# Two-layer graph network with attention, expert mixture and a gated recurrence

A Trainium2 kernel in raw Bass, and a series of changes to it. Each change is traced through the code, then its result is given.

The kernel runs five engine programs that only semaphores order: SP and ACT load the inputs, PE does matmuls and transposes, ACT the table functions, DVE the elementwise work and Pool the sums of exponentials. Layer 0 is masked attention followed by a mixture of experts; layer 1 is graph attention followed by a recurrence over all N = 2048 rows. In the recurrence, PE accumulates three gates in banks 0 to 2 or 3 to 5, alternating every HALF = 64 steps and preparing the idle three banks ahead. ACT puts the second gate's Tanh into column 0 of bank 6 or 7 by the parity of t, and DVE forms h1, h2, c_ and hc, counting each so that the next step can start. States pass through the 128-column ring_h, keep_half moves them to HH, and PE transposes HH so that DVE can add X.

## The inputs

The reference program's inputs, by name, type and shape:

~~~text
x: float32 [2048, 128]
adj: int32 [2048, 2048]
L0_gnn_Wq: float32 [128, 128]
L0_gnn_Wk: float32 [128, 128]
L0_ffn_W1: float32 [128, 512]
L0_ffn_b1: float32 [512]
L0_ffn_Wg: float32 [512, 8]
L0_ffn_bg: float32 [8]
L0_ffn_Wd: float32 [8, 512, 128]
L0_ffn_bd: float32 [8, 128]
L1_gnn_W_fc: float32 [128, 128]
L1_gnn_b_fc: float32 [128]
L1_gnn_w_att: float32 [256]
L1_gnn_b_att: float32 []
L1_ffn_U_i: float32 [128, 128]
L1_ffn_V_i: float32 [128, 128]
L1_ffn_b_i: float32 [128]
L1_ffn_U_f: float32 [128, 128]
L1_ffn_V_f: float32 [128, 128]
L1_ffn_b_f: float32 [128]
L1_ffn_U_c: float32 [128, 128]
L1_ffn_V_c: float32 [128, 128]
L1_ffn_b_c: float32 [128]
L1_ffn_U_o: float32 [128, 128]
L1_ffn_V_o: float32 [128, 128]
L1_ffn_b_o: float32 [128]
~~~

## The kernel

This version passes the check below. Parts that the changes do not touch are left out, as marked.

~~~python
from contextlib import ExitStack
import concourse.bass as bass
from concourse import mybir
from concourse.alu_op_type import AluOpType as ALU
FP32 = mybir.dt.float32
BF16 = mybir.dt.bfloat16
FP16 = mybir.dt.float16
INT32 = mybir.dt.int32
ACT = mybir.ActivationFunctionType
AX = mybir.AxisListType
P = 128
BIG = 1.0e30
LN_EPS = 1e-5
COS_EPS = 1e-4
SCALE_H = 2.0 ** 8
FP16_MAX = 65504.0
SCALE_QK = 2.0 ** 6
class Chain:
    def __init__(self, engine, semaphore, base=0):
        self.engine, self.semaphore, self.base, self.count = engine, semaphore, base, 0
    def step(self, instruction):
        instruction.then_inc(self.semaphore, 1)
        self.count += 1
        self.engine.wait_ge(self.semaphore, self.base + self.count)
def build_program(nc, a, out):
    x_d, adj_d = a["x"], a["adj"]
    N = x_d.shape[0]
    NT = N // P
    CH = 512
    NCH = N // CH
    TPC = CH // P
    HID = a["L0_ffn_W1"].shape[1]
    KB = HID // P
    NE = a["L0_ffn_Wg"].shape[1]
    STEPS = 128
    HALF = STEPS // 2
    NGATE = 3
    NRING = 4
    PADDS = NT - 2
    with ExitStack() as ctx:
        def sb(name, shape, dtype=FP32):
            return ctx.enter_context(nc.sbuf_tensor(name, shape, dtype))
        def sem(name):
            return ctx.enter_context(nc.semaphore(name))
        X = sb("X", [P, NT, P])
        F = sb("F", [P, NT, P])
        FT = sb("FT", [P, N + HALF])
        MASK = sb("MASK", [P, NT, N], BF16)
        MASKT = sb("MASKT", [P, NT, N], BF16)
# ... lines 50 to 53 left out
        WT = sb("WT", [P, 2, P])
# ... lines 55 to 79 left out
        WORK = 10752
        work = sb("work", [P, WORK])
        def region(at, words, pattern=None, **sizes):
            view = work[:, at:at + words]
            return view.rearrange(pattern, **sizes) if pattern else view
        QKT = [region(w * N, N).bitcast(FP16).rearrange("p (w n) -> p w n", w=2) for w in range(2)]
        adj_rows = [work[:, 2 * N + s * N:3 * N + s * N].bitcast(INT32) for s in range(2)]
        QK = region(4 * N, 2 * CH, "p (t w d) -> p t w d", t=TPC, w=2)
        Wraw = region(4 * N + 2 * CH, 2 * P, "p (w d) -> p w d", w=2)
        RING = 3 * N + CH
        arg = [FT[:, CH * k:CH * (k + 1)] for k in range(NRING)]
        E = [region(RING + CH * k, CH) for k in range(NRING)]
# ... lines 92 to 94 left out
        HT = [region(0, KB * CH, "p (k n) -> p k n", k=KB),
              F[:].rearrange("p t d -> p (t d)").rearrange("p (k n) -> p k n", k=KB)]
        Wd = region(N, KB * NE * P, "p (k e c) -> p k e c", k=KB, e=NE)
        YB = region(3 * N, NE * P, "p (e c) -> p e c", e=NE)
        YW = region(3 * N + NE * P, NE * P, "p (e c) -> p e c", e=NE)
# ... lines 100 to 107 left out
        HH = region(0, N + HALF)
        SMALL = N + HALF + STEPS
# ... lines 110 to 115 left out
        U = mask_words[:, 0:NGATE * P].rearrange("p (g d) -> p g d", g=NGATE)
        V = mask_words[:, NGATE * P:2 * NGATE * P].rearrange("p (g d) -> p g d", g=NGATE)
# ... lines 118 to 121 left out
        VH_AT = 4 * NGATE * P + NGATE * 3 * P // 2
        Vhalf = mask_words[:, VH_AT:VH_AT + NGATE * P // 2].bitcast(FP16).rearrange("p (g d) -> p g d", g=NGATE)
        psum = ctx.enter_context(nc.psum_tensor("psum", [P, 8, CH], FP32))
        def bank(k):
            return psum[:, k, :]
        def bank_rows(k):
            return psum[:, k, :].rearrange("p (t d) -> p t d", d=P)
# ... lines 129 to 163 left out
        def _(sp):
            sp.dma_start(X[:], x_d.rearrange("(t p) d -> p t d", p=P)).then_inc(x_loaded, 16)
            for pair, base in (("Wq", 0), ("Wk", 1)):
                sp.dma_start(Wraw[:, base, :], a[f"L0_gnn_{pair}"]).then_inc(wqk_loaded, 16)
            adj_pairs = adj_d.rearrange("(b s p) n -> b s p n", s=2, p=P)
            with sp.Fori(0, NT // 2) as b:
                for s in range(2):
                    sp.wait_ge(mask_rows, 2 * b + s + 1)
                    sp.dma_start(adj_rows[s], adj_pairs[bass.ds(b, 1), s, :, :].rearrange("b p n -> p (b n)")).then_inc(adj_loaded[s], 16)
            sp.wait_ge(g[0]["rows_added"], NCH + 1)
            for k in range(KB):
                sp.dma_start(Wd[:, k, :, :], a["L0_ffn_Wd"][:, k * P:(k + 1) * P, :].rearrange("e p c -> p e c")).then_inc(wd_loaded, 16)
            sp.dma_start(bd, a["L0_ffn_bd"].rearrange("(o e) c -> o e c", o=1).to_broadcast([P, NE, P])).then_inc(wd_loaded, 16)
            sp.wait_ge(mask_free, NT)
            for k, name in enumerate(("i", "c", "o")):
                sp.dma_start(U[:, k, :], a[f"L1_ffn_U_{name}"]).then_inc(rec_loaded, 16)
                sp.dma_start(V[:, k, :], a[f"L1_ffn_V_{name}"]).then_inc(rec_loaded, 16)
                sp.dma_start(gate_bias[:, k, :], a[f"L1_ffn_b_{name}"].rearrange("(o d) -> o d", o=1)).then_inc(rec_loaded, 16)
            out_chunks = out.rearrange("(c t p) d -> c p t d", p=P, t=TPC)
            for c in range(NCH):
                sp.wait_ge(result_ready, c + 1)
                sp.dma_start(out_chunks[c], result[:, c, :, :]).then_inc(stored, 16)
            sp.wait_ge(stored, 16 * NCH)
        @block.gpsimd
        def _(pool):
            pool.memset(identity[:], 1.0).then_inc(zeroed, 1)
            pool.memset(identity_b[:], 1.0).then_inc(zeroed, 1)
            pool.memset(ones[:], 1.0).then_inc(constants, 1)
            for e in range(NE):
                pool.memset(rank[:, e:e + 1], float(NE - e)).then_inc(constants, 1)
            pool.wait_ge(zeroed, 2)
            for m in (identity, identity_b):
                pool.affine_select(out=m[:], in_=m[:], compare_op=ALU.is_equal, fill=0.0, base=0,
                                   pattern=[[-1, P]], channel_multiplier=1).then_inc(constants, 1)
            def sum_exps(s):
                with pool.Fori(0, NCH) as c:
                    for j in range(1, NT - 1):
                        pool.wait_ge(s["e_ready"], c * NT + j + 1)
                        if j == 1:
                            pool.wait_ge(s["e_summed"], c + 1)
                        else:
                            pool.wait_ge(s["e_added"], c * PADDS + j - 1)
                        pool.tensor_tensor(esum, E[0] if j == 1 else esum, E[j % NRING], ALU.add).then_inc(s["e_added"], 1)
            sum_exps(g[0])
            pool.wait_ge(h2_taken, NCH)
            pool.wait_ge(gat_loaded, 80)
            pool.tensor_tensor(product[0], H2, watt[:, 0, :].unsqueeze(1).to_broadcast([P, NT, P]), ALU.mult).then_inc(src_product, 1)
            sum_exps(g[1])
        @block.tensor
        def _(pe):
            pe.wait_ge(constants, NE + 3)
            pe.wait_ge(wqk_loaded, 32)
            for w in range(2):
                last = nc.tensor.transpose(bank_rows(0)[:, w, :], Wraw[:, w, :], identity[:])
            last.then_inc(wt_transposed, 1)
            pe.wait_ge(wt_copied, 1)
            def transpose_rows(n, chunks, b0=0):
                for c in chunks:
                    pe.wait_ge(f_ready, n * NCH + c + 1)
                    if c >= 2:
                        pe.wait_ge(ft_copied, n * NCH + c - 1)
                    for t in range(TPC):
                        last = nc.tensor.transpose(bank_rows(b0 + c % 2)[:, t, :], F[:, TPC * c + t, :], identity[:])
                    last.then_inc(ft_transposed, 1)
            transpose_rows(0, range(NCH))
            pe.wait_ge(ft_copied, NCH)
            def transpose_mask(it):
                b0 = 4 * (it % 2)
                pe.wait_ge(mask_rows, it + 3)
                pe.wait_ge(mask_copied, it + 1)
                into = psum[:, b0:b0 + 2, :].rearrange("p b n -> p (b n)").bitcast(BF16)
                for j in range(NT):
                    last = nc.tensor.transpose(
                        into[:, j * P:(j + 1) * P],
                        MASK[:, it, j * P:(j + 1) * P], identity_b[:])
                last.then_inc(mask_transposed, 1)
            for c in range(NCH):
                pe.wait_ge(qk_scaled, c + 1)
                for t in range(TPC):
                    last = nc.tensor.matmul(psum[:, 2 + t // 2, (t % 2) * 2 * P:(t % 2 + 1) * 2 * P],
                                            FT[:, (TPC * c + t) * P:(TPC * c + t + 1) * P],
                                            WT[:].rearrange("p w d -> p (w d)"), start=True, stop=True)
                last.then_inc(qk_ready, 1)
                for it in range(max(c * TPC - 2, 0), c * TPC + 2):
# ... lines 248 to 251 left out
                for w in range(2):
                    for t in range(TPC):
                        last = nc.tensor.transpose(bank_rows(6 + w)[:, t, :], QK[:, t, w, :], identity[:])
                last.then_inc(qk_transposed, 1)
            transpose_mask(NT - 2)
# ... lines 257 to 260 left out
            def row_sums(s, c):
                pe.wait_ge(s["e_summed"], c + 2)
                pe.wait_ge(s["rows_added"], c + 1)
                for t in range(TPC):
                    last = nc.tensor.matmul(bank(5)[:, t:t + 1], esum_all[:, t * P:(t + 1) * P], ones[:, 0:1],
                                            start=True, stop=True)
                last.then_inc(s["den_ready"], 1)
            def rows_back(s, c):
                pe.wait_ge(s["ot_copied"], c + 1)
                for t in range(TPC):
                    last = nc.tensor.transpose(bank_rows(6)[:, t, :], OTs[:, t * P:(t + 1) * P], identity[:])
                last.then_inc(s["rows_ready"], 1)
            def attend(s, c, values, first, ahead):
                for j in range(NT):
                    ahead(j)
                    if j == 3 and not first:
                        row_sums(s, c - 1)
                    if j == 5 and not first:
                        rows_back(s, c - 1)
                    pe.wait_ge(s["e_ready"], c * NT + j + 1)
                    if j == 0 and not first:
                        pe.wait_ge(s["ot_copied"], c)
                    nc.tensor.matmul(bank(4), values[:, j, :], E[j % NRING], start=j == 0,
                                     stop=j == NT - 1).then_inc(s["e_used"], 1)
            s = g[0]
            def score(c, j):
                pe.wait_ge(s["arg_ready"], c * NT + j + 1)
                for q_part, k_part in ((0, 1), (1, 0), (0, 0)):
                    last = nc.tensor.matmul(bank(j % NRING), QKT[q_part][:, 0, j * P:(j + 1) * P],
                                            QKT[k_part][:, 1, bass.ds(c * CH, CH)],
                                            start=q_part < k_part, stop=q_part == k_part)
                last.then_inc(s["s_ready"], 1)
            def scores_ahead(c, last_chunk=False):
                def ahead(j):
                    if j + 2 < NT:
                        score(c, j + 2)
                    elif not last_chunk:
                        score(c + 1, j + 2 - NT)
                return ahead
            score(0, 0)
            score(0, 1)
            attend(s, 0, F, True, scores_ahead(0))
            with pe.Fori(1, NCH - 1) as c:
                attend(s, c, F, False, scores_ahead(c))
            attend(s, NCH - 1, F, False, scores_ahead(NCH - 1, last_chunk=True))
            row_sums(s, NCH - 1)
            rows_back(s, NCH - 1)
            def hidden(c):
                for k in range(KB):
                    pe.wait_ge(ht_gelu, c * KB + k + 1)
                    nc.tensor.matmul(bank(6 + k % 2), W1[:, k * P:(k + 1) * P], FT[:, c * CH:(c + 1) * CH],
                                     start=True, stop=True).then_inc(ht_ready, 1)
            transpose_rows(1, range(NCH))
            pe.wait_ge(ffn_loaded, 64)
# ... lines 315 to 317 left out
            for c in range(NCH):
                for t in range(TPC):
                    pe.wait_ge(y_taken, c * TPC + t + 1)
                    b0 = 3 * (t % 2)
                    for k in range(KB):
                        if t == 0:
                            pe.wait_ge(ht_gelu, c * KB + k + 3)
                        lhsT = HT[c % 2][:, k, t * P:(t + 1) * P]
                        nc.tensor.matmul(bank(b0 + 2)[:, 0:NE], lhsT, Wg[:, k, :], start=k == 0, stop=k == KB - 1)
                        for half in range(2):
                            last = nc.tensor.matmul(
                                bank(b0 + half), lhsT,
                                Wd[:, k, half * NE // 2:(half + 1) * NE // 2, :].rearrange("p e c -> p (e c)"),
                                start=k == 0, stop=k == KB - 1)
                    last.then_inc(y_ready, 1)
                    if t == 1 and c + 1 < NCH:
                        hidden(c + 1)
            pe.wait_ge(y_taken, NT + 2)
            transpose_rows(2, range(2))
            pe.wait_ge(gat_loaded, 80)
            for c in range(NCH):
# ... lines 339 to 341 left out
                for t in range(TPC):
                    i = TPC * c + t
                    last = nc.tensor.matmul(bank_rows(2 + c % 2)[:, t, :], FT[:, i * P:(i + 1) * P], Wfc[:],
                                            start=True, stop=True)
                last.then_inc(h2_ready, 1)
                if c < 2:
                    transpose_rows(2, (c + 2,))
            pe.wait_ge(h2_taken, NCH)
            for c in range(NCH):
                pe.wait_ge(sdiag_ready, c + 1)
                nc.tensor.matmul(bank(4 + c), ones[:], dst_diag[:, c * TPC:(c + 1) * TPC, :].rearrange("p t d -> p (t d)"),
                                 start=True, stop=True).then_inc(srow_ready, 1)
            for t in range(NT):
                last = nc.tensor.matmul(bank(0)[:, 0:P], ones[:], H2[:, t, :], start=t == 0, stop=t == NT - 1)
            last.then_inc(mean_ready, 1)
            pe.wait_ge(srow_copied, NCH)
            s = g[1]
            def shift_row(c):
                pe.wait_ge(s["diag_ready"], c + 1)
                nc.tensor.matmul(psum[:, bass.ds(c, 1), :].rearrange("p o n -> p (o n)"), ones[:],
                                 diag.rearrange("p t d -> p (t d)"), start=True, stop=True).then_inc(s["shift_row_ready"], 1)
            def shift_ahead(c):
                def ahead(j):
                    if j == NT - 2:
                        shift_row(c + 1)
                return ahead
            shift_row(0)
            attend(s, 0, H2, True, shift_ahead(0))
            with pe.Fori(1, NCH - 1) as c:
                attend(s, c, H2, False, shift_ahead(c))
            attend(s, NCH - 1, H2, False, lambda j: None)
            row_sums(s, NCH - 1)
            rows_back(s, NCH - 1)
            transpose_rows(3, range(2), b0=6)
            def gate_biases(k, gate):
                nc.tensor.matmul(bank(NGATE * k + gate)[:, 0:HALF], gate_bias[:, gate, :], ones[0:1, 0:HALF],
                                 start=True, stop=False, skip_group_check=True)
            def gate_inputs(k, gate, at):
                nc.tensor.matmul(bank(NGATE * k + gate)[:, 0:HALF], U[:, gate, :], FT[:, at:at + HALF],
                                 start=False, stop=False, skip_group_check=True)
            pe.wait_ge(rec_loaded, 16 * 3 * NGATE)
            pe.wait_ge(ft_copied, 3 * NCH + 1)
            for gate in range(NGATE):
                gate_biases(0, gate)
                gate_inputs(0, gate, 0)
            transpose_rows(3, range(2, NCH), b0=6)
            pe.wait_ge(ft_copied, 4 * NCH)
            pe.wait_ge(rec_start, 1)
            for t in range(N):
                    k, col, q = t // HALF % 2, t % HALF, t % 2
                    def upper(gate, *parts):
                        for part in parts:
                            nc.tensor.matmul(bank(NGATE * k + gate)[:, col:col + 1], Vparts[:, gate, part, :], h1[:, q:q + 1],
                                             start=False, stop=False, skip_group_check=True)
                    def lower(gate, summed):
                        nc.tensor.matmul(bank(NGATE * k + gate)[:, col:col + 1], Vhalf[:, gate, :], h2[:, q:q + 1],
                                         start=False, stop=True, skip_group_check=True).then_inc(summed, 1)
                    pe.wait_ge(h1_ready, t + 1)
                    upper(0, 2, 1, 0)
                    upper(1, 2, 1, 0)
                    upper(2, 2)
                    pe.wait_ge(h2_part_ready, t + 1)
                    lower(0, i_summed)
                    lower(1, g_summed)
                    upper(2, 1, 0)
                    lower(2, o_summed)
                    if t - col + HALF < N and col in (2, 4, 6):
                        gate_biases(1 - k, col // 2 - 1)
                    if t - col + HALF < N and col in (3, 5, 7):
                        gate_inputs(1 - k, col // 2 - 1, t - col + HALF)
            pe.wait_ge(hh_ready, N // HALF + 1)
            for c in range(NCH):
                if c >= 2:
                    pe.wait_ge(result_ready, c - 1)
                for t in range(TPC):
                    at = HALF + (TPC * c + t) * P
                    last = nc.tensor.transpose(bank_rows(c % 2)[:, t, :], HH[:, at:at + P], identity[:])
                last.then_inc(out_transposed, 1)
        @block.scalar
        def _(act):
            act.dma_start(W1[:], a["L0_ffn_W1"]).then_inc(ffn_loaded, 16)
            act.dma_start(b1[:], a["L0_ffn_b1"].rearrange("(k p) -> p k", p=P),
                          allow_slow_non_contiguous=True).then_inc(ffn_loaded, 16)
            act.dma_start(Wg[:], a["L0_ffn_Wg"].rearrange("(k p) e -> p k e", p=P)).then_inc(ffn_loaded, 16)
            act.dma_start(bg[:], a["L0_ffn_bg"].rearrange("(o e) -> o e", o=1).to_broadcast([P, NE])).then_inc(ffn_loaded, 16)
            act.dma_start(Wfc[:], a["L1_gnn_W_fc"]).then_inc(gat_loaded, 16)
            act.dma_start(bfc[:], a["L1_gnn_b_fc"].rearrange("(o d) -> o d", o=1).to_broadcast([P, P])).then_inc(gat_loaded, 16)
            for w in range(2):
                act.dma_start(watt[:, w, :], a["L1_gnn_w_att"].rearrange("(w o d) -> w o d", w=2, o=1)[w].to_broadcast([P, P])).then_inc(gat_loaded, 16)
            act.dma_start(batt[:], a["L1_gnn_b_att"].rearrange("(o d) -> o d", o=1).to_broadcast([P, 1])).then_inc(gat_loaded, 16)
            roots = [0]
            def root(n):
                roots[0] += 1
                act.wait_ge(var_ready, roots[0])
                nc.scalar.activation(std[:, 0:n], var[:, 0:n], ACT.Sqrt).then_inc(std_ready, 1)
            def copy_ft(n, b0=0):
                for c in range(NCH):
                    act.wait_ge(ft_transposed, n * NCH + c + 1)
                    nc.scalar.copy(FT[:, c * CH:(c + 1) * CH], bank(b0 + c % 2)).then_inc(ft_copied, 1)
            act.wait_ge(wt_transposed, 1)
            nc.scalar.copy(WT[:].rearrange("p w d -> p (w d)"), bank(0)[:, 0:2 * P]).then_inc(wt_copied, 1)
            root(NT)
            copy_ft(0)
            act.sem_inc(mask_copied, 2)
            act.sem_inc(upper_ready, 1)
            def copy_mask(c, m):
                it, b0 = c * TPC + m, 4 * (m % 2)
                act.wait_ge(mask_transposed, it + 1)
                nc.scalar.copy(MASKT[:, :, bass.ds(it * P, P)],
                               psum[:, b0:b0 + 2, :].rearrange("p b n -> p (b n)").bitcast(BF16)
                               .rearrange("p (j i) -> p j i", i=P)).then_inc(mask_copied, 1)
            def norms(c, first):
                act.wait_ge(qk_ready, c + 1)
                act.wait_ge(qk_transposed, c + 1)
                nc.scalar.activation(QK.rearrange("p t w d -> p (t w d)"), psum[:, 2:4, :].rearrange("p b n -> p (b n)"),
                                     ACT.Square).then_inc(qk_squared, 1)
                if not first:
                    copy_mask(c, -2)
                    copy_mask(c, -1)
# ... lines 461 to 465 left out
                nc.scalar.copy(QKT[0][:, :, bass.ds(c * CH, CH)], psum[:, 6:8, :]).then_inc(upper_ready, 1)
            norms(0, True)
            with act.Fori(1, NCH) as c:
                norms(c, False)
            copy_mask(NCH, -2)
            copy_mask(NCH, -1)
            def copy_output(s, c):
                act.wait_ge(s["e_used"], c * NT + NT)
                act.wait_ge(s["rows_ready"], c + 1)
                nc.scalar.copy(OTs, bank(4)).then_inc(s["ot_copied"], 1)
            def exps(s, scale):
                def chunk(c, first):
                    for j in range(NT):
                        act.wait_ge(s["arg_ready"], c * NT + j + 1 + NRING)
                        if j >= NRING or not first:
                            back = j - NRING
                            if back == -1:
# ... lines 483 to 488 left out
                        nc.scalar.activation(E[j % NRING], arg[j % NRING], ACT.Exp, scale=scale).then_inc(s["e_ready"], 1)
                        if j == 0 and not first:
                            copy_output(s, c - 1)
                chunk(0, True)
                with act.Fori(1, NCH) as c:
                    chunk(c, False)
# ... lines 495 to 502 left out
            def gelus(c):
                nc.scalar.preload_act_table(ACT.Gelu)
                if c >= 2:
                    act.wait_ge(y_ready, (c - 1) * TPC)
                for k in range(KB):
                    act.wait_ge(ht_ready, c * KB + k + 1)
                    nc.scalar.activation(HT[c % 2][:, k, :], bank(6 + k % 2), ACT.Gelu, bias=b1[:, k:k + 1]).then_inc(ht_gelu, 1)
                nc.scalar.preload_act_table(ACT.Exp)
            gelus(0)
            for c in range(NCH):
                for t in range(TPC):
                    if t == 1 and c + 1 < NCH:
                        gelus(c + 1)
                    act.wait_ge(lg_ready, c * TPC + t + 1)
                    nc.scalar.activation(ex[:], lg[:], ACT.Exp, bias=nmx[:], accum_out=se[:]).then_inc(ex_ready, 1)
            root(NT)
            nc.scalar.preload_act_table(ACT.Exp)
            copy_ft(2)
            for c in range(NCH):
                act.wait_ge(srow_ready, c + 1)
                nc.scalar.copy(s_row[:, c * CH:(c + 1) * CH], bank(4 + c)).then_inc(srow_copied, 1)
            exps(g[1], 1.0)
            root(NT)
            nc.scalar.preload_act_table(ACT.Sigmoid)
            copy_ft(3, b0=6)
            for t in range(N):
                    k, col, q = t // HALF % 2, t % HALF, slice(t % 2, t % 2 + 1)
                    act.wait_ge(i_summed, t + 1)
                    nc.scalar.activation(sig_i[:, q], bank(NGATE * k)[:, col:col + 1], ACT.Sigmoid).then_inc(i_ready, 1)
                    act.wait_ge(g_summed, t + 1)
                    nc.scalar.activation(bank(6 + t % 2)[:, 0:1], bank(NGATE * k + 1)[:, col:col + 1], ACT.Tanh).then_inc(g_ready, 1)
                    act.wait_ge(o_summed, t + 1)
                    nc.scalar.activation(sig_o[:, q], bank(NGATE * k + 2)[:, col:col + 1], ACT.Sigmoid).then_inc(o_ready, 1)
                    act.wait_ge(g_ready, t + 1)
                    act.wait_ge(hc_ready, t + 1)
                    nc.scalar.activation(tanh_c[:, q], bank(6 + t % 2)[:, 0:1], ACT.Tanh,
                                         bias=hc[:, q], scale=sig_i[:, q]).then_inc(tanh_ready, 1)
        @block.vector
        def _(dve):
            v = nc.vector
            chain = Chain(dve, dve_chain)
            roots = [0]
            def inverse_root(link, n, gain=1.0):
                link.step(v.reciprocal(rstd[:, 0:n], std[:, 0:n]))
                link.step(v.tensor_tensor(newton[:, 0:n], rstd[:, 0:n], rstd[:, 0:n], ALU.mult))
                link.step(v.tensor_tensor(newton[:, 0:n], newton[:, 0:n], var[:, 0:n], ALU.mult))
                link.step(v.tensor_scalar(newton[:, 0:n], newton[:, 0:n], -0.5 * gain, 1.5 * gain, ALU.mult, ALU.add))
                link.step(v.tensor_tensor(rstd[:, 0:n], rstd[:, 0:n], newton[:, 0:n], ALU.mult))
            def statistics(rows):
                for t in rows:
                    last = v.bn_stats(stats[:, t, :], X[:, t, :])
                    if t == rows[-1]:
                        chain.step(last)
            def layernorm(rows):
                statistics(rows)
                for t in range(NT):
                    last = v.bn_aggr(meanvar[:, t, :], stats[:, t, :])
                chain.step(last)
                v.tensor_scalar(var[:], meanvar[:, :, 1], LN_EPS, None, ALU.add).then_inc(var_ready, 1)
                roots[0] += 1
                dve.wait_ge(std_ready, roots[0])
                inverse_root(chain, NT)
                for t in range(NT):
                    last = v.tensor_scalar(F[:, t, :], X[:, t, :], meanvar[:, t, 0:1], rstd[:, t:t + 1],
                                           ALU.subtract, ALU.mult)
                    if t % TPC == TPC - 1:
                        last.then_inc(f_ready, 1)
            def make_mask(c, m):
                dve.wait_ge(adj_loaded[m % 2], 16 * (2 * c + m // 2 + 1))
                v.tensor_scalar(MASK[:, bass.ds(c * TPC + m, 1), :].rearrange("p o n -> p (o n)"), adj_rows[m % 2],
                                0.0, -BIG, ALU.is_le, ALU.mult).then_inc(mask_rows, 1)
# ... lines 574 to 603 left out
            def attend(s, c, first, mask_score, weigh_sums, add_rows, steps, ahead=lambda c, j: None):
                for j in range(NT):
                    if j >= NRING or not first:
                        dve.wait_ge(s["e_ready"], c * NT + j + 1 - NRING)
                    mask_score(c, j)
                    if not first:
                        if j == 3:
                            close_sum(s, c - 1)
# ... lines 612 to 616 left out
            def close_sum(s, c):
                dve.wait_ge(s["e_added"], (c + 1) * PADDS)
                dve.wait_ge(s["e_ready"], (c + 1) * NT)
                dve.wait_ge(s["den_ready"], c + 1)
                v.tensor_tensor(esum_all, esum, E[(NT - 1) % NRING], ALU.add).then_inc(s["e_summed"], 1)
            def invert_sums(s, c, steps):
                link = Chain(dve, s["chain"], c * steps)
                dve.wait_ge(s["den_ready"], c + 2)
                link.step(v.tensor_scalar(empty[:], bank(5)[:, 0:TPC], 0.0, None, ALU.is_equal))
                link.step(v.tensor_tensor(den[:], bank(5)[:, 0:TPC], empty[:], ALU.add))
                link.step(v.reciprocal(rden[:], den[:]))
                return link
            def tile_of(rows, t):
                return rows[:, bass.ds(t, 1), :].rearrange("p o d -> p (o d)")
            def x_row(c, t):
                return tile_of(X, c * TPC + t)
            def add_output(s, c):
                dve.wait_ge(s["rows_ready"], c + 2)
                for t in range(TPC):
                    last = v.scalar_tensor_tensor(x_row(c, t), bank_rows(6)[:, t, :], rden[:, t:t + 1], x_row(c, t),
                                                  ALU.mult, ALU.add)
                last.then_inc(s["rows_added"], 1)
            def open_graph(s):
                dve.sem_inc(s["arg_ready"], NRING)
                dve.sem_inc(s["rows_added"], 1)
                dve.sem_inc(s["e_summed"], 1)
                dve.sem_inc(s["den_ready"], 1)
                dve.sem_inc(s["rows_ready"], 1)
            def close_graph(s, weigh_sums, steps):
                close_sum(s, NCH - 1)
                weigh_sums(s, NCH - 1, steps)
                add_output(s, NCH - 1)
                dve.wait_ge(s["rows_added"], NCH + 1)
            s = g[0]
            open_graph(s)
            def mask_score_0(c, j):
                dve.wait_ge(s["s_ready"], c * NT + j + 1)
                v.scalar_tensor_tensor(arg[j % NRING], bank(j % NRING), -SCALE_QK ** 2,
                                       MASKT[:, j:j + 1, bass.ds(c * CH, CH)].rearrange("p o n -> p (o n)"),
                                       ALU.add, ALU.min).then_inc(s["arg_ready"], 1)
            def weigh_sums_0(s, c, steps):
                link = invert_sums(s, c, steps)
                link.step(v.tensor_scalar(wrow[:], empty[:], 0.5, 0.5, ALU.mult, ALU.add))
                link.step(v.tensor_scalar(rden[:], rden[:], 0.5, None, ALU.mult))
                for t in range(TPC):
                    last = v.scalar_tensor_tensor(x_row(c, t), F[:, bass.ds(c * TPC + t, 1), :].rearrange("p o d -> p (o d)"),
                                                  wrow[:, t:t + 1], x_row(c, t), ALU.mult, ALU.add)
                link.step(last)
                assert link.count == steps
            def statistics_0(c, j):
                if j == 10:
                    link = Chain(dve, g0_stats, c - 1)
                    dve.wait_ge(s["rows_added"], c + 1)
                    for t in range(TPC):
                        last = v.bn_stats(tile_of(stats, c * TPC + t - TPC), tile_of(X, c * TPC + t - TPC))
                    link.step(last)
            attend(s, 0, True, mask_score_0, weigh_sums_0, add_output, 6)
            with dve.Fori(1, NCH) as c:
                attend(s, c, False, mask_score_0, weigh_sums_0, add_output, 6, statistics_0)
# ... lines 676 to 680 left out
            with dve.Fori(0, NCH) as c:
                for t in range(TPC):
                    b0 = 3 * (t % 2)
                    link = Chain(dve, x_chain, (c * TPC + t) * 10)
                    dve.wait_ge(y_ready, c * TPC + t + 1)
                    link.step(v.tensor_tensor(lg[:], bank(b0 + 2)[:, 0:NE], bg[:], ALU.add))
                    v.tensor_reduce(nmx[:], lg[:], AX.X, ALU.max, negate=True).then_inc(lg_ready, 1)
                    link.step(v.tensor_tensor(YB, psum[:, b0:b0 + 2, :].rearrange("p b (e c) -> p (b e) c", c=P), bd, ALU.add))
                    dve.wait_ge(ex_ready, c * TPC + t + 1)
# ... lines 690 to 720 left out
            def largest(t):
                if t >= 1:
                    dve.wait_ge(mask_free, t)
                v.tensor_tensor_reduce(scratch, s_row, MASK[:, t, :], 1.0, -3.0e38, ALU.add, ALU.max,
                                       s_max[:, t:t + 1]).then_inc(mask_free, 1)
            def shifts(c):
                here = slice(c * TPC, (c + 1) * TPC)
                dve.wait_ge(mask_free, (c + 1) * TPC)
                chain.step(v.tensor_tensor(s_max[:, here], s_max[:, here], s_src[:, here], ALU.add))
                chain.step(v.tensor_tensor(s_shift[:, here], s_src[:, here], s_max[:, here], ALU.subtract))
                if c >= 1:
                    dve.wait_ge(s["shift_row_ready"], c)
                v.tensor_tensor(diag, identity[:].unsqueeze(1).to_broadcast([P, TPC, P]),
                                s_shift[:, here].unsqueeze(2).to_broadcast([P, TPC, P]),
                                ALU.mult).then_inc(s["diag_ready"], 1)
            def shifts_ahead(c, j):
                if c + 1 < NCH and j in (2, 5, 9, 11):
                    largest((c + 1) * TPC + (2, 5, 9, 11).index(j))
                if c + 1 < NCH and j == 12:
                    shifts(c + 1)
                if c >= 1 and j == 13:
                    dve.wait_ge(s["rows_added"], c + 1)
                    statistics(range((c - 1) * TPC, c * TPC))
# ... lines 744 to 747 left out
            dve.wait_ge(mean_ready, 1)
            chain.step(v.tensor_scalar(mean, bank(0)[:, 0:P], 1.0 / N, None, ALU.mult))
            shifts(0)
            def mask_score_1(c, j):
                if j == 0:
                    dve.wait_ge(s["shift_row_ready"], c + 1)
                v.scalar_tensor_tensor(arg[j % NRING], bank(c), s_dst[:, j:j + 1], MASKT[:, j, c * CH:(c + 1) * CH],
                                       ALU.add, ALU.min).then_inc(s["arg_ready"], 1)
            def weigh_sums_1(s, c, steps):
                link = invert_sums(s, c, steps)
                for t in range(TPC):
                    last = v.scalar_tensor_tensor(x_row(c, t), mean, empty[:, t:t + 1], x_row(c, t), ALU.mult, ALU.add)
                link.step(last)
                assert link.count == steps
            for c in range(NCH):
                attend(s, c, c == 0, mask_score_1, weigh_sums_1, add_output, 4, shifts_ahead)
            dve.wait_ge(rec_loaded, 16 * 3 * NGATE)
            chain.step(v.tensor_scalar(Vres, V, 1.0 / SCALE_H, None, ALU.mult))
            chain.step(v.tensor_scalar(Vhalf, Vres, FP16_MAX, -FP16_MAX, ALU.min, ALU.max))
            for part in range(3):
                chain.step(v.tensor_copy(Vparts[:, :, part, :], Vres))
                if part < 2:
                    chain.step(v.tensor_tensor(Vres, Vres, Vparts[:, :, part, :], ALU.subtract))
            v.memset(FT[:, N:N + HALF], 0.0).then_inc(rec_start, 1)
            chain.step(v.memset(ring_h, 0.0))
            close_graph(s, weigh_sums_1, 4)
            layernorm(range(NT - TPC, NT))
            def keep_half(start, half):
                into = HH[:, start + half * HALF:start + (half + 1) * HALF]
                v.tensor_scalar(into, ring_h[:, (1 - half) * HALF:(2 - half) * HALF], 1.0 / SCALE_H, None, ALU.mult).then_inc(hh_ready, 1)
            v.memset(hc[:, 0:1], 0.0).then_inc(hc_ready, 1)
            v.memset(h1[:, 0:1], 0.0).then_inc(h1_ready, 1)
            v.memset(h2[:, 0:1], 0.0).then_inc(h2_part_ready, 1)
            for t in range(N):
                    u = t % STEPS
                    q, r = slice(t % 2, t % 2 + 1), slice(1 - t % 2, 2 - t % 2)
                    dve.wait_ge(o_ready, t + 1)
                    v.tensor_scalar(o_scaled[:, q], sig_o[:, q], SCALE_H, None, ALU.mult).then_inc(o_scaled_ready, 1)
                    dve.wait_ge(tanh_ready, t + 1)
                    dve.wait_ge(o_scaled_ready, t + 1)
                    v.tensor_tensor_reduce(h1[:, r], tanh_c[:, q], o_scaled[:, q], 1.0, 0.0, ALU.mult, ALU.add,
                                           ring_h[:, u:u + 1]).then_inc(h1_ready, 1)
                    dve.wait_ge(h1_ready, t + 2)
                    v.tensor_tensor(h2[:, r], ring_h[:, u:u + 1], h1[:, r], ALU.subtract).then_inc(h2_part_ready, 1)
                    dve.wait_ge(hc_ready, t + 1)
                    v.scalar_tensor_tensor(c_[:, q], bank(6 + u % 2)[:, 0:1], sig_i[:, q], hc[:, q],
                                           ALU.mult, ALU.add).then_inc(c_ready, 1)
                    dve.wait_ge(c_ready, t + 1)
                    v.scalar_tensor_tensor(hc[:, r], ring_h[:, u:u + 1], 1.0 / SCALE_H, c_[:, q],
                                           ALU.mult, ALU.mult).then_inc(hc_ready, 1)
                    if u % HALF == 4:
                        keep_half(t - u, u // HALF)
            keep_half(N, 0)
            for c in range(NCH):
                dve.wait_ge(out_transposed, c + 1)
                v.tensor_tensor(result[:, c, :, :], bank_rows(c % 2), X[:, c * TPC:(c + 1) * TPC, :], ALU.add).then_inc(result_ready, 1)
_INS = ['x', 'adj', 'L0_gnn_Wq', 'L0_gnn_Wk', 'L0_ffn_W1', 'L0_ffn_b1', 'L0_ffn_Wg', 'L0_ffn_bg', 'L0_ffn_Wd',
        'L0_ffn_bd', 'L1_gnn_W_fc', 'L1_gnn_b_fc', 'L1_gnn_w_att', 'L1_gnn_b_att',
        'L1_ffn_U_i', 'L1_ffn_V_i', 'L1_ffn_b_i', 'L1_ffn_U_c', 'L1_ffn_V_c', 'L1_ffn_b_c',
        'L1_ffn_U_o', 'L1_ffn_V_o', 'L1_ffn_b_o']
def kernel(**inputs):
    import numpy as _np
    import concourse.bacc as _bacc
    from concourse import mybir as _mybir
    from concourse.bass_utils import run_bass_kernel_spmd as _run
    nc = _bacc.Bacc("TRN2", target_bir_lowering=False, num_devices=1)
    arrays, args = {}, {}
    for name in _INS:
        a = _np.ascontiguousarray(inputs[name])
        if a.ndim == 0:
            a = a.reshape(1)
        arrays[f"in_{name}_dram"] = a
        args[name] = nc.dram_tensor(f"in_{name}_dram", a.shape, _mybir.dt.from_np(a.dtype), kind="ExternalInput").ap()
    out = nc.dram_tensor("out_0_dram", inputs['x'].shape, _mybir.dt.float32, kind="ExternalOutput").ap()
    build_program(nc, args, out)
    r = _run(nc, [arrays], core_ids=[0])
    return r.results[0]["out_0_dram"]
~~~

## The check

Each version is built for the chip and then run in the instruction-level simulator with its race detector on. The run must end, and the outputs must be finite and agree with the reference within bounds. A version can fail by a data race (a PSUM bank conflict among them), a semaphore race, a deadlock, NaN or inf, wrong values, a read of memory that it has not written, or a refusal by the build. The simulator fills memory that was never written with NaN and refuses most reads of bytes that still belong to an earlier tile.

## Change 1, to the kernel above

~~~diff
--- before.py
+++ after.py
@@ -405,6 +405,9 @@
                     lower(1, g_summed)
                     upper(2, 1, 0)
                     lower(2, o_summed)
+                    if col not in range(2, 8):
+                        for part in range(3):
+                            nc.tensor.matmul(bank(7)[:, 0:2 * P], identity_b[:], MASKT[:, part, 0:2 * P], start=True, stop=True)
                     if t - col + HALF < N and col in (2, 4, 6):
                         gate_biases(1 - k, col // 2 - 1)
                     if t - col + HALF < N and col in (3, 5, 7):
@@ -530,12 +533,12 @@
                     act.wait_ge(i_summed, t + 1)
                     nc.scalar.activation(sig_i[:, q], bank(NGATE * k)[:, col:col + 1], ACT.Sigmoid).then_inc(i_ready, 1)
                     act.wait_ge(g_summed, t + 1)
-                    nc.scalar.activation(bank(6 + t % 2)[:, 0:1], bank(NGATE * k + 1)[:, col:col + 1], ACT.Tanh).then_inc(g_ready, 1)
+                    nc.scalar.activation(bank(6)[:, t % 2:t % 2 + 1], bank(NGATE * k + 1)[:, col:col + 1], ACT.Tanh).then_inc(g_ready, 1)
                     act.wait_ge(o_summed, t + 1)
                     nc.scalar.activation(sig_o[:, q], bank(NGATE * k + 2)[:, col:col + 1], ACT.Sigmoid).then_inc(o_ready, 1)
                     act.wait_ge(g_ready, t + 1)
                     act.wait_ge(hc_ready, t + 1)
-                    nc.scalar.activation(tanh_c[:, q], bank(6 + t % 2)[:, 0:1], ACT.Tanh,
+                    nc.scalar.activation(tanh_c[:, q], bank(6)[:, t % 2:t % 2 + 1], ACT.Tanh,
                                          bias=hc[:, q], scale=sig_i[:, q]).then_inc(tanh_ready, 1)
         @block.vector
         def _(dve):
@@ -790,7 +793,7 @@
                     dve.wait_ge(h1_ready, t + 2)
                     v.tensor_tensor(h2[:, r], ring_h[:, u:u + 1], h1[:, r], ALU.subtract).then_inc(h2_part_ready, 1)
                     dve.wait_ge(hc_ready, t + 1)
-                    v.scalar_tensor_tensor(c_[:, q], bank(6 + u % 2)[:, 0:1], sig_i[:, q], hc[:, q],
+                    v.scalar_tensor_tensor(c_[:, q], bank(6)[:, t % 2:t % 2 + 1], sig_i[:, q], hc[:, q],
                                            ALU.mult, ALU.add).then_inc(c_ready, 1)
                     dve.wait_ge(c_ready, t + 1)
                     v.scalar_tensor_tensor(hc[:, r], ring_h[:, u:u + 1], 1.0 / SCALE_H, c_[:, q],
~~~

The change has PE issue three extra matmuls from MASKT into bank(7) on most recurrence steps, and moves the Tanh result of the second gate from alternating banks to two alternating columns of bank(6). Two things are to be checked: whether nothing live remains in bank(7) while those matmuls run, and whether ACT's write of one column of bank(6) stays apart from DVE's read of the other.

Before the loop, bank(7) takes the odd chunks of `transpose_rows(3, ..., b0=6)`, and ACT empties them in `copy_ft(3, b0=6)`. `pe.wait_ge(ft_copied, 4 * NCH)` asks for all 16 copies before step 0. In the loop the gates use banks 0 to 5, and all three uses of the Tanh value now name bank(6). Nothing live is in bank(7) while the extra matmuls run.

At step 0 DVE writes h2, which raises `h2_part_ready` to 2, and only then reads column 0 of bank(6) for `c_`. The count of 2 lets PE run `lower(1, g_summed)` of step 1, and `g_summed` at 2 lets ACT write Tanh to column 1. ACT's latest wait on `hc_ready` was for 1, which the memset meets; its wait for 2 stands after the Tanh write.

The write can therefore meet the read. The Trainium skill, on its page "PSUM — Partial Sum Buffer", says two engines in one bank and quadrant collide even at disjoint columns, so this is a data race on bank 6.

Verdict: it fails with a data race.

Result: the version failed with a data race.

~~~text
PsumBankConflict: PSUM bank conflict (core 0): Activation WRITE(psum) and the earlier DVE READ(psum) both use PSUM bank 6, partitions 0-31, and nothing orders them: the earlier instruction is DVE instruction #766 and engine Activation is only synchronized with DVE instructions through #765. Two engines may not access one 2048-byte PSUM bank within the same 32-partition quadrant at the same time, reads included and whether or not their bytes overlap (here partitions 0-127 on DVE and 0-127 on Activation): the bank is one single-ported RAM per partition and the hardware does not arbitrate. On trn2 the NEFF runs to completion and NRT reports TRAINIUM_NC_ERROR_TYPE_PSUM_COLLISION (NRT_EXEC_COMPLETED_WITH_ERR, code 1004), a colliding read can return corrupted data and a colliding Activation or DVE write is mostly dropped; measured for every pairing of a PE write, an Activation read or write and a DVE read or write in one block, clean across quadrants and across banks. Order the two with a semaphore wait, or put them on different banks. (neuron-cc's scheduler fences such pairs, in a pass concourse does not run; Tile serializes the accesses to each PSUM bank.)
[cut]
~~~

## Change 2, to the kernel above

~~~diff
--- before.py
+++ after.py
@@ -379,7 +379,7 @@
             def gate_inputs(k, gate, at):
                 nc.tensor.matmul(bank(NGATE * k + gate)[:, 0:HALF], U[:, gate, :], FT[:, at:at + HALF],
                                  start=False, stop=False, skip_group_check=True)
-            pe.wait_ge(rec_loaded, 16 * 3 * NGATE)
+            pe.wait_ge(rec_start, 1)
             pe.wait_ge(ft_copied, 3 * NCH + 1)
             for gate in range(NGATE):
                 gate_biases(0, gate)
~~~

The change makes PE wait on rec_start instead of rec_loaded before its first gate_biases and gate_inputs. Two things are to be checked: whether the increment of rec_start comes only after all nine loads counted by rec_loaded have landed, and whether DVE can reach the memset that increments rec_start without needing anything PE issues after this wait.

SP loads U, V and gate_bias for three gates, nine transfers of 16, so `rec_loaded` ends at 144. DVE passes `dve.wait_ge(rec_loaded, 16 * 3 * NGATE)`, the same 144, before it scales V and splits it into Vparts. After that it issues `v.memset(FT[:, N:N + HALF], 0.0).then_inc(rec_start, 1)`. A count of 1 in `rec_start` therefore implies that all nine loads have landed, including the gate_bias and U that PE reads next.

Just before the changed line PE runs `transpose_rows(3, range(2), b0=6)`, which waits for `f_ready` at 13 and 14. Those counts come from `layernorm(range(NT - TPC, NT))`, which DVE issues after the memset and after `close_graph`. When PE arrives at the new wait, DVE has already gone past the instruction that satisfies it. The memset needs nothing from PE beyond this point, so no circle can form.

The wait on `ft_copied` at 13 still protects the first 64 columns of FT. Both operands of `gate_inputs` and `gate_biases` are ready and ordered.

Verdict: it passes the check.

Result: the version passed the check.

## Change 3, to the kernel above

~~~diff
--- before.py
+++ after.py
@@ -414,7 +414,7 @@
                 if c >= 2:
                     pe.wait_ge(result_ready, c - 1)
                 for t in range(TPC):
-                    at = HALF + (TPC * c + t) * P
+                    at = (TPC * c + t) * P
                     last = nc.tensor.transpose(bank_rows(c % 2)[:, t, :], HH[:, at:at + P], identity[:])
                 last.then_inc(out_transposed, 1)
         @block.scalar
~~~

The change drops the offset HALF from the columns of HH that PE transposes for the output. Two things are to be checked: whether the wait on hh_ready covers every column of HH that is now read, and whether column at of HH, as keep_half fills it, holds the hidden state of the row to which the result adds it.

`keep_half` runs whenever `u % HALF == 4`, at t = 4, 68, 132 and so on: 32 calls in the loop, each raising `hh_ready` by one. `keep_half(N, 0)` is the 33rd, and PE waits for `N // HALF + 1`, which is 33. Together the calls fill columns 0 to 2111 of HH. The new reads span columns 0 to 2047, so every column read is written and ordered.

State t goes to column t % 128 of ring_h. At t = 4 `keep_half(0, 0)` copies ring_h columns 64 to 127 into HH columns 0 to 63, and these are still the zeros of `v.memset(ring_h, 0.0)`. At t = 68 `keep_half(0, 1)` copies ring_h columns 0 to 63, states 0 to 63, into HH columns 64 to 127. Column 64 + t of HH therefore holds state t.

PE now transposes column r for output row r, and DVE adds it to X row r. Rows 0 to 63 receive zero, every later row r receives state r - 64, and states 1984 to 2047 never reach the output. The numbers are finite and wrong.

Verdict: it gives wrong values.

Result: the version gave wrong values.

~~~text
output 0 (2048, 128): relative error 7.095e-02 (under 2e-2 is asked for); farthest at (315, 108): -2.0300345420837402 for -3.6886165142059326
~~~

## Change 4, to the kernel above

~~~diff
--- before.py
+++ after.py
@@ -790,7 +790,7 @@
                     dve.wait_ge(h1_ready, t + 2)
                     v.tensor_tensor(h2[:, r], ring_h[:, u:u + 1], h1[:, r], ALU.subtract).then_inc(h2_part_ready, 1)
                     dve.wait_ge(hc_ready, t + 1)
-                    v.scalar_tensor_tensor(c_[:, q], bank(6 + u % 2)[:, 0:1], sig_i[:, q], hc[:, q],
+                    v.scalar_tensor_tensor(c_[:, q], bank(6)[:, t % 2:t % 2 + 1], sig_i[:, q], hc[:, q],
                                            ALU.mult, ALU.add).then_inc(c_ready, 1)
                     dve.wait_ge(c_ready, t + 1)
                     v.scalar_tensor_tensor(hc[:, r], ring_h[:, u:u + 1], 1.0 / SCALE_H, c_[:, q],
~~~

The change makes DVE's computation of c_ read column t % 2 of bank(6) instead of column 0 of bank(6 + u % 2). Two things are to be checked: whether that column holds the Tanh value ACT wrote for the same step at both parities of t, and whether DVE's read of bank(6) in odd steps stays apart from ACT's write there for the next step.

ACT writes the Tanh of step t to `bank(6 + t % 2)[:, 0:1]`. At even t the new read finds it in column 0 of bank(6). At odd t it lies in bank(7), and column 1 of bank(6) still holds a transposed feature row from `transpose_rows(3, ..., b0=6)`. So `c_` is wrong at odd steps, which is one fault, visible only when the outputs are compared.

At step 1 DVE's h2 raises `h2_part_ready` to 3, and only afterwards does `c_`, waiting for `hc_ready` at 2, read bank(6). PE's step 2 needs `h1_ready` and `h2_part_ready` at 3, then `lower(1, g_summed)` raises `g_summed` to 3, and ACT writes the Tanh of step 2 to column 0 of bank(6). ACT's latest direct wait on DVE was `hc_ready` at 2, which covers hc of step 0. Its wait for 3 comes after the write.

Nothing orders that write behind the step 1 read. Columns 0 and 1 differ, but the Trainium skill's "PSUM — Partial Sum Buffer" page makes bank and quadrant the unit of collision. The data race on bank 6 arises at step 2, before any output exists.

Verdict: it fails with a data race.

Result: the version failed with a data race.

~~~text
PsumBankConflict: PSUM bank conflict (core 0): Activation WRITE(psum) and the earlier DVE READ(psum) both use PSUM bank 6, partitions 0-31, and nothing orders them: the earlier instruction is DVE instruction #772 and engine Activation is only synchronized with DVE instructions through #771. Two engines may not access one 2048-byte PSUM bank within the same 32-partition quadrant at the same time, reads included and whether or not their bytes overlap (here partitions 0-127 on DVE and 0-127 on Activation): the bank is one single-ported RAM per partition and the hardware does not arbitrate. On trn2 the NEFF runs to completion and NRT reports TRAINIUM_NC_ERROR_TYPE_PSUM_COLLISION (NRT_EXEC_COMPLETED_WITH_ERR, code 1004), a colliding read can return corrupted data and a colliding Activation or DVE write is mostly dropped; measured for every pairing of a PE write, an Activation read or write and a DVE read or write in one block, clean across quadrants and across banks. Order the two with a semaphore wait, or put them on different banks. (neuron-cc's scheduler fences such pairs, in a pass concourse does not run; Tile serializes the accesses to each PSUM bank.)
[cut]
~~~

## Change 5, to the kernel above

~~~diff
--- before.py
+++ after.py
@@ -405,10 +405,14 @@
                     lower(1, g_summed)
                     upper(2, 1, 0)
                     lower(2, o_summed)
-                    if t - col + HALF < N and col in (2, 4, 6):
-                        gate_biases(1 - k, col // 2 - 1)
-                    if t - col + HALF < N and col in (3, 5, 7):
-                        gate_inputs(1 - k, col // 2 - 1, t - col + HALF)
+                    if 1 <= col < 55:
+                        for part in range(3):
+                            nc.tensor.matmul(bank(NGATE * (1 - k) + 2)[:, P:3 * P], identity_b[:], MASKT[:, part, 0:2 * P],
+                                             start=True, stop=True, skip_group_check=True)
+                    if t - col + HALF < N and col in (56, 58, 60):
+                        gate_biases(1 - k, (col - 56) // 2)
+                    if t - col + HALF < N and col in (57, 59, 61):
+                        gate_inputs(1 - k, (col - 56) // 2, t - col + HALF)
             pe.wait_ge(hh_ready, N // HALF + 1)
             for c in range(NCH):
                 if c >= 2:
~~~

The change has PE issue three extra matmuls into columns P to 3 * P of the idle half's third gate bank for col 1 to 54, and moves gate_biases and gate_inputs to col 56 to 61. Two things are to be checked: whether ACT's last read of that bank precedes the first extra matmul, and whether gate_biases and gate_inputs fully prepare all three banks before the next half.

Let a half begin at step T. ACT last reads the idle third bank for sig_o at step T - 1. The first extra matmul comes at step T + 1, after PE has waited for `h1_ready` at T + 2. DVE raises that in step T, having waited for `o_ready` at T + 1, so the read is long done. In the first half the idle bank is 5, last read by `invert_sums` in `close_graph`. The `layernorm` after it raises the `f_ready` counts that PE awaited in `transpose_rows(3, ...)`.

The extra matmuls end at col 54. `gate_biases` runs at col 56, 58 and 60 for gates 0, 1 and 2, and `gate_inputs` at 57, 59 and 61, all before col 63. By the Trainium skill's page "PSUM — Partial Sum Buffer", a first matmul clears the written bits of its whole bank in the quadrants it writes. Here each bias, with `start=True`, then overwrites columns 0 to 63 and the inputs add to it. Leftovers in columns 128 to 383 are never read.

When k flips, the extra matmuls move to the bank just released, so no live gate loses its bits.

Verdict: it passes the check.

Result: the version passed the check.
